# Expert token embedding, dilated attention and gated feed-forward tower with residuals

A Trainium2 kernel in raw Bass, and a series of changes to it. Each change is traced through the code, then its result is given.

The kernel streams 8192 tokens through the tower in 32 chunks of 256, as a software pipeline in which `run_steps` drives each engine's own `step` function and a lag selects the chunk that each piece of work handles. SP loads ids and weights and stores outputs, PE does the transposes and matmuls into the eight PSUM banks, ACT and DVE evacuate and transform them, and the pool does further work on SBUF data such as the output bias. The first ten and the last steps are unrolled and the middle is a hardware loop of four steps per trip; most SBUF buffers alternate by chunk parity or in fours. Bias setup, weight splitting and the clearing of `v_diag` run once, ahead of the first chunk's steps or woven into them. Only semaphore counts order the engines, and each wait names the count it needs.

## The inputs

The reference program's inputs, by name, type and shape:

~~~text
x: int32 [64, 128]
L0_tok_domain_map: int32 [50257]
L0_tok_emb_table: float32 [50257, 256]
L0_tok_W_exp: float32 [8, 32, 256]
L0_tok_W_proj: float32 [8, 256, 32]
L0_attn_beta: float32 [16]
L0_attn_Wq: float32 [256, 256]
L0_attn_bq: float32 [256]
L0_attn_Wk: float32 [256, 256]
L0_attn_bk: float32 [256]
L0_attn_Wv: float32 [256, 256]
L0_attn_bv: float32 [256]
L0_attn_Wo: float32 [256, 256]
L0_attn_bo: float32 [256]
L0_ffn_Wg: float32 [256, 8]
L0_ffn_bg: float32 [8]
L0_ffn_We: float32 [256, 256]
L0_ffn_be: float32 [256]
~~~

## The kernel

This version passes the check below. Parts that the changes do not touch are left out, as marked.

~~~python
import concourse.bass as bass
from concourse import mybir
from contextlib import ExitStack
FP32 = mybir.dt.float32
BF16 = mybir.dt.bfloat16
FP32R = mybir.dt.float32r
INT32 = mybir.dt.int32
ALU = mybir.AluOpType
ACT = mybir.ActivationFunctionType
AX = mybir.AxisListType
SEQ, BATCH = 64, 128
DIM = 256
VOCAB = 50257
N_DOM, EXPAND = 8, 32
HEADS, D_HEAD = 16, 16
DILATION = 4
N_EXP = 8
LN_EPS = 1e-5
TOKENS = SEQ * BATCH
TILE = 128
CHUNK = 2 * TILE
N_CHUNK = TOKENS // CHUNK
BLOCK = 32
BLOCKS = TILE // BLOCK
HALVES = DIM // 128
QUAD_HEADS = HEADS // 4
C_IDENT, C_MASK, C_SLOT, C_DOMAIN, C_END = 0, 128, 160, 164, 166
# ... lines 28 to 33 left out
IDS_LAG, LAST_LAG = -2, 5
LOOP_FROM, LOOP_TO = 10, 30
def run_steps(engine, step):
    def peeled(n):
        step(lambda lag: Chunk(n - lag) if 0 <= n - lag < N_CHUNK else None)
    for n in range(LOOP_FROM):
        peeled(n)
    with engine.Fori(0, (LOOP_TO - LOOP_FROM) // 4) as j:
        for s in range(4):
            step(lambda lag: Chunk(LOOP_FROM + s - lag, j))
    for n in range(LOOP_TO, N_CHUNK + LAST_LAG):
        peeled(n)
def is_first(c):
    return isinstance(c.k, int) and c.k == 0
def wait_past(engine, sem, count):
    if not isinstance(count, int) or count > 0:
        engine.wait_ge(sem, count)
def at_most_all(count, per_chunk=1):
    return min(count, per_chunk * N_CHUNK) if isinstance(count, int) else count
def build_lm_tower(nc, ids, domain_map, emb_table, w_exp, w_proj, wq, wk, wv, wo, bo, wg, bg, we, be,
                   columns, consts, out):
    ctx = ExitStack()
    with ctx:
        def sb(name, shape, dt=FP32):
            return ctx.enter_context(nc.sbuf_tensor(name, shape, dt))
        def sem(name):
            return ctx.enter_context(nc.semaphore(name))
        const_sb = sb("const_sb", [128, C_END])
        ident = const_sb[:, C_IDENT:C_IDENT + 128]
        causal = const_sb[:, C_MASK:C_MASK + BLOCK]
        slot_mask = const_sb[:, C_SLOT:C_SLOT + 4]
        row_domain = const_sb[:, C_DOMAIN:C_DOMAIN + 2]
        ident_bf = sb("ident_bf", [128, 128], BF16)
        ones_bf = sb("ones_bf", [128, 128], BF16)
        w_exp_sb = sb("w_exp_sb", [128, HALVES, DIM])
        w_proj_sb = sb("w_proj_sb", [128, HALVES, DIM])
        wq_sb = sb("wq_sb", [128, HALVES, DIM])
        wk_sb = sb("wk_sb", [128, HALVES, DIM])
        wv_sb = sb("wv_sb", [128, HALVES, DIM])
        wo_sb = sb("wo_sb", [128, HALVES, DIM])
        wf_sb = sb("wf_sb", [128, HALVES, DIM + N_EXP])
        columns_sb = sb("columns_sb", [128, 4, HALVES])
        bq_sb, bk_sb, bv_sb, beta_sb = (columns_sb[:, n, :] for n in range(4))
        q_scale = sb("q_scale", [128, HALVES])
        q_bias = sb("q_bias", [128, HALVES])
        N_BIAS = 2 * DIM + N_EXP
        parts_of = {name: [sb(f"{name}_{part}", [128, HALVES, width], FP32R) for part in ("hi", "lo")]
                    for name, width in (("w_exp", DIM), ("w_proj", DIM), ("wq", DIM), ("wk", DIM), ("wv", DIM), ("wo", DIM), ("wf", DIM + N_EXP))}
        bias_row = sb("bias_row", [1, N_BIAS])
        bias_rest = sb("bias_rest", [1, N_BIAS])
        bias_rest2 = sb("bias_rest2", [1, N_BIAS])
        bo_sb = sb("bo_sb", [128, DIM])
        bias_parts = sb("bias_parts", [128, N_BIAS], BF16)
        minus_half = sb("minus_half", [128, 2])
        minus_one = sb("minus_one", [128, 2])
        eps = sb("eps", [128, 2])
        def pair(name, shape, dt=FP32):
            return [sb(f"{name}{p}", shape, dt) for p in range(2)]
        id_sb = pair("id_sb", [128, 2], INT32)
        dom_int = pair("dom_int", [128, 2], INT32)
        dom_bf = pair("dom_bf", [128, 2], BF16)
        def four(name, shape, dt=FP32):
            return [sb(f"{name}{p}", shape, dt) for p in range(4)]
        base = pair("base", [128, 2, DIM])
        base_hi = pair("base_hi", [128, HALVES, CHUNK], FP32R)
        base_lo = pair("base_lo", [128, HALVES, CHUNK], FP32R)
        dom_row = pair("dom_row", [128, CHUNK])
        expert_t = pair("expert_t", [128, HALVES, CHUNK])
        expert_hi = pair("expert_hi", [128, HALVES, CHUNK], FP32R)
        expert_lo = pair("expert_lo", [128, HALVES, CHUNK], FP32R)
        h1 = four("h1", [128, 2, DIM])
        h1_bo = four("h1_bo", [128, 2, DIM])
        xn1 = pair("xn1", [128, 2, DIM])
        xn1_hi = pair("xn1_hi", [128, HALVES, CHUNK], FP32R)
        xn1_lo = pair("xn1_lo", [128, HALVES, CHUNK], FP32R)
        q_t = pair("q_t", [128, HALVES, CHUNK])
        k_t = pair("k_t", [128, HALVES, CHUNK])
        k_slots = pair("k_slots", [128, HALVES, 4, CHUNK])
        v_diag = pair("v_diag", [128, 2, BLOCKS, 4, D_HEAD + 1, 4])
        scores = pair("scores", [128, 16, BLOCK])
        shifted = pair("shifted", [128, 16, BLOCK])
        probs = pair("probs", [128, 16, BLOCK])
        probs_t = [[sb(f"probs_t{p}{t}", [128, 16, BLOCK]) for t in range(2)] for p in range(2)]
        score_max = pair("score_max", [128, 16])
        prob_inv = pair("prob_inv", [128, 2, HEADS])
        context = pair("context", [128, 2, HEADS, D_HEAD])
        ctx_hi = pair("ctx_hi", [128, HALVES, CHUNK], FP32R)
        ctx_lo = pair("ctx_lo", [128, HALVES, CHUNK], FP32R)
        h2 = four("h2", [128, 2, DIM])
        xn2 = pair("xn2", [128, 2, DIM])
        xn2_hi = pair("xn2_hi", [128, HALVES, CHUNK], FP32R)
        xn2_lo = pair("xn2_lo", [128, HALVES, CHUNK], FP32R)
        out_sb = pair("out_sb", [128, 2, DIM])
        gate_max = pair("gate_max", [128, 2])
        gate_shift = pair("gate_shift", [128, 2, N_EXP])
        gate_exp = pair("gate_exp", [128, 2, N_EXP])
        gate_sum = pair("gate_sum", [128, 2])
        gate_best = pair("gate_best", [128, 2])
        ln = []
        for w in (1, 2):
            ln.append(dict(
                raw=pair(f"ln{w}_raw", [128, 2, 6]), stat=pair(f"ln{w}_stat", [128, 2, 2]),
                var=pair(f"ln{w}_var", [128, 2]), rstd=pair(f"ln{w}_rstd", [128, 2]),
                mr=pair(f"ln{w}_mr", [128, 2]), shift=pair(f"ln{w}_shift", [128, 2])))
        ps = ctx.enter_context(nc.psum_tensor("ps", [128, 8, 512], FP32))
        def halves(bank):
            return ps[:, bank, :].rearrange("p (a n) -> p a n", a=2)
        ps_ctx = ps[:, 0:2, 0:HEADS * (D_HEAD + 1)].rearrange("p t (m e) -> p t m e", m=HEADS)
        ps_bo, ps_wo_bv = ps[:, 0, 0:DIM], ps[0:1, 1, 0:DIM]
        ps_ctx_t, ps_xn2_t = halves(0), halves(1)
        ps_base_t, ps_attn = halves(2), halves(2)
        ps_k = halves(3)
        ps_scores = [ps[:, bank, :].rearrange("p (m t) -> p m t", t=BLOCK) for bank in (3, 2)]
        ps_ffn = ps[:, 4:6, 0:DIM + N_EXP]
        ps_dom, ps_expert = ps[:, 4, 0:CHUNK], halves(5)
        ps_v = halves(6)
        ps_q, ps_xn1_t, ps_tok = halves(7), halves(7), halves(7)
        s_consts, s_wexp, s_wproj, s_qkvw, s_wof, s_rows, s_columns = (
            sem(n) for n in ("consts_in", "wexp_in", "wproj_in", "qkv_weights_in", "wo_wffn_in", "bias_rows_in",
                             "columns_in"))
        s_passed = sem("passed")
        s_setup_v, s_setup_g, s_setup_a, s_setup_p = (sem(n) for n in ("setup_vector", "setup_pool", "setup_act",
                                                                       "setup_pe"))
        v_diag_cleared, weights_hi, weights_lo = (sem(n) for n in ("v_diag_cleared", "weights_hi", "weights_lo"))
        ids_in, base_in, dom_in, out_stored = ([sem(f"{n}{p}") for p in range(2)]
                                               for n in ("ids_in", "base_in", "dom_in", "out_stored"))
        dom_cast = sem("dom_cast")
        base_turned, dom_spread, expert_done, tok_done, xn1_turned = (
            sem(n) for n in ("base_turned", "dom_spread", "expert_done", "tok_done", "xn1_turned"))
        q_done, k_done, v_done, ctx_done, ctx_turned, attn_done, xn2_turned, ffn_done = (
            sem(n) for n in ("q_done", "k_done", "v_done", "ctx_done", "ctx_turned", "attn_done", "xn2_turned",
                             "ffn_done"))
        scores_done, scores_masked, max_done, scores_shifted, exp_done, probs_turned = (
                [sem(f"{n}{t}") for t in range(2)]
                for n in ("scores_done", "scores_masked", "max_done", "scores_shifted", "exp_done",
                          "probs_turned"))
        base_hi_saved, dom_saved, expert_hi_saved, xn1_saved, xn1_hi_saved, k_saved, q_saved, v_saved, ctx_hi_saved, xn2_saved, \
            xn2_hi_saved, gate_exp_done = (
                sem(n) for n in ("base_hi_saved", "dom_saved", "expert_hi_saved", "xn1_saved", "xn1_hi_saved", "k_saved", "q_saved",
                                 "v_saved", "ctx_hi_saved", "xn2_saved", "xn2_hi_saved", "gate_exp_done"))
        base_lo_saved, expert_masked, h1_saved, xn1_lo_saved, k_spread, inv_done, ctx_saved, ctx_lo_saved, h2_saved, xn2_lo_saved, gate_max_done, \
            gate_shifted, gate_sum_done, gate_ready, out_saved = (
                sem(n) for n in ("base_lo_saved", "expert_masked", "h1_saved", "xn1_lo_saved", "k_spread", "inv_done", "ctx_saved", "ctx_lo_saved",
                                 "h2_saved", "xn2_lo_saved", "gate_max_done", "gate_shifted", "gate_sum_done",
                                 "gate_ready", "out_saved"))
        ln_raw = [sem(f"ln{w}_raw_done") for w in (1, 2)]
        ln_stat = [sem(f"ln{w}_stat_done") for w in (1, 2)]
# ... lines 181 to 185 left out
        def stand_alone(engine, c):
            if not isinstance(c.k, int):
                engine.sem_inc(s_passed, 1)
# ... lines 189 to 192 left out
        def _(sp):
            def load_ids(c):
                wait_past(sp, base_in[c.par], 32 * c.pair)
                wait_past(sp, dom_in[c.par], 32 * c.pair)
                stand_alone(sp, c)
                sp.dma_start(id_sb[c.par][:, :], ids_by_chunk[c.k]).then_inc(ids_in[c.par], 16)
            load_ids(Chunk(0))
            load_ids(Chunk(1))
            sp.dma_start(const_sb[:, :], consts).then_inc(s_consts, 16)
            sp.dma_start(columns_sb[:, :, :], columns).then_inc(s_columns, 16)
            sp.dma_start(w_exp_sb[:, :, :], w_exp.rearrange("(a p) m -> p a m", p=128)).then_inc(s_wexp, 16)
            sp.dma_start(w_proj_sb[:, :, :], w_proj.rearrange("(a p) m -> p a m", p=128)).then_inc(s_wproj, 16)
            sp.wait_ge(base_in[0], 32)
            for w, dst in ((wq, wq_sb), (wk, wk_sb), (wv, wv_sb)):
                sp.dma_start(dst[:, :, :], w.rearrange("(a p) m -> p a m", p=128)).then_inc(s_qkvw, 16)
            sp.dma_start(wo_sb[:, :, :], wo.rearrange("(a p) m -> p a m", p=128)).then_inc(s_wof, 16)
            sp.dma_start(wf_sb[:, :, 0:DIM], we.rearrange("(a p) m -> p a m", p=128)).then_inc(s_wof, 16)
            sp.dma_start(wf_sb[:, :, DIM:], wg.rearrange("(a p) m -> p a m", p=128)).then_inc(s_wof, 16)
            for b, at, n in ((bo, 0, DIM), (be, DIM, DIM), (bg, 2 * DIM, N_EXP)):
                sp.dma_start(bias_row[0:1, at:at + n], b.rearrange("(a n) -> a n", a=1)).then_inc(s_rows, 16)
            def step(chunk_of):
                if (c := chunk_of(IDS_LAG)) is not None:
                    load_ids(c)
                if (c := chunk_of(LAST_LAG)) is not None:
                    sp.wait_ge(out_saved, 2 * c.k + 2)
                    stand_alone(sp, c)
                    sp.dma_start(out_by_chunk[c.k], out_sb[c.par][:, :, :]).then_inc(out_stored[c.par], 16)
            run_steps(sp, step)
            for p in range(2):
                sp.wait_ge(out_stored[p], 16 * (N_CHUNK // 2))
        @block.gpsimd
        def _(pool):
# ... lines 225 to 263 left out
            def add_output_bias(c):
                pool.wait_ge(h1_saved, c.k + 1)
                if is_first(c):
                    pool.wait_ge(s_setup_a, 2)
                wait_past(pool, h2_saved, c.k - 3)
# ... lines 269 to 298 left out
        def _(act):
            act.wait_ge(s_columns, 16)
            act.activation(q_scale[:, :], beta_sb[:, :], ACT.Exp, scale=-1.0).then_inc(s_setup_a, 1)
            def round_weights(names, sbs, arrived, count):
                act.wait_ge(arrived, count)
                for name, w_sb in zip(names, sbs):
                    act.activation(parts_of[name][0][:, :, :], w_sb[:, :, :], ACT.Copy).then_inc(weights_hi, 1)
            round_weights(("w_exp",), (w_exp_sb,), s_wexp, 16)
            round_weights(("w_proj",), (w_proj_sb,), s_wproj, 16)
            def save_domains(c):
                act.wait_ge(dom_spread, c.k + 1)
                wait_past(act, expert_masked, c.k - 1)
                act.activation(dom_row[c.par][:, :], ps_dom, ACT.Copy).then_inc(dom_saved, 1)
# ... lines 312 to 319 left out
            def save_hi(c, psum, hi, produced, saved, used):
                act.wait_ge(produced, c.k + 1)
                wait_past(act, used, c.k - 1)
                act.activation(hi[c.par][:, :, :], psum, ACT.Copy).then_inc(saved, 1)
            def save_expert_hi(c):
                act.wait_ge(expert_masked, c.k + 1)
                wait_past(act, tok_done, c.k - 1)
                act.activation(expert_hi[c.par][:, :, :], expert_t[c.par][:, :, :], ACT.Copy)\
                   .then_inc(expert_hi_saved, 1)
            def save_output_bias():
                act.wait_ge(s_setup_p, 2)
                act.activation(bo_sb[:, :], ps_bo, ACT.Copy).then_inc(s_setup_a, 1)
            def gate_exponentials(c):
                act.wait_ge(gate_shifted, c.k + 1)
                wait_past(act, gate_sum_done, c.k - 1)
                act.activation(gate_exp[c.par][:, :, :], gate_shift[c.par][:, :, :], ACT.Exp)\
                   .then_inc(gate_exp_done, 1)
# ... lines 337 to 343 left out
            def save_q(c):
                act.wait_ge(q_done, c.k + 1)
                if is_first(c):
                    act.wait_ge(s_setup_v, 3)
                for t in range(2):
                    wait_past(act, scores_done[t], c.k - 1)
# ... lines 350 to 353 left out
            def save_v_diagonal(c):
                act.wait_ge(v_done, c.k + 1)
                wait_past(act, ctx_done, c.k - 1)
                if isinstance(c.k, int) and c.k < 2:
                    act.wait_ge(v_diag_cleared, 2 * c.k + 2)
                for b in range(BLOCKS):
                    for u in range(4):
                        last = act.activation(v_diag[c.par][32 * u:32 * u + 32, :, b, u, 0:D_HEAD, :],
                                              ps_v[32 * b:32 * b + 32, :, 64 * u:64 * u + 64]
                                              .rearrange("p t (d i) -> p t d i", i=4), ACT.Copy)
                last.then_inc(v_saved, 1)
            def exponentials(c, t):
                act.wait_ge(scores_shifted[t], c.k + 1)
                wait_past(act, probs_turned[t], c.k)
                act.activation(probs[t][:, :, :], shifted[t][:, :, :], ACT.Exp).then_inc(exp_done[t], 1)
            def step(chunk_of):
                if (c := chunk_of(5)) is not None:
                    normalise(1, c, h2[c.quad], xn2, xn2_saved, xn2_turned)
                if (c := chunk_of(2)) is not None:
                    save_k(c)
                if (c := chunk_of(0)) is not None:
                    save_hi(c, ps_base_t, base_hi, base_turned, base_hi_saved, expert_done)
                if (c := chunk_of(4)) is not None:
                    save_hi(c, ps_ctx_t, ctx_hi, ctx_turned, ctx_hi_saved, attn_done)
                if (c := chunk_of(0)) is not None:
                    save_domains(c)
                    if is_first(c):
                        round_weights(("wq", "wk", "wv"), (wq_sb, wk_sb, wv_sb), s_qkvw, 16 * 3)
                if (c := chunk_of(5)) is not None:
                    save_hi(c, ps_xn2_t, xn2_hi, xn2_turned, xn2_hi_saved, ffn_done)
                if (c := chunk_of(3)) is not None:
                    if is_first(c):
                        save_output_bias()
                    exponentials(c, 0)
                    exponentials(c, 1)
                if (c := chunk_of(2)) is not None:
                    save_q(c)
                if (c := chunk_of(1)) is not None:
                    normalise(0, c, h1[c.quad], xn1, xn1_saved, xn1_turned)
                if (c := chunk_of(0)) is not None:
                    save_expert_hi(c)
                if (c := chunk_of(1)) is not None:
                    save_hi(c, ps_xn1_t, xn1_hi, xn1_turned, xn1_hi_saved, v_done)
                if (c := chunk_of(2)) is not None:
                    save_v_diagonal(c)
                if (c := chunk_of(5)) is not None:
                    gate_exponentials(c)
                if (c := chunk_of(1)) is not None:
                    if is_first(c):
                        round_weights(("wo", "wf"), (wo_sb, wf_sb), s_wof, 16 * 3)
            run_steps(act, step)
        @block.vector
        def _(dve):
            dve.wait_ge(s_consts, 16)
            dve.tensor_copy(ident_bf[:, :], ident)
            dve.memset(ones_bf[:, :], 1.0)
            dve.memset(bias_parts[:, :], 0.0).then_inc(s_setup_v, 1)
            dve.wait_ge(s_setup_a, 1)
            dve.tensor_scalar(q_scale[:, :], q_scale[:, :], float(D_HEAD) ** -0.5, None, ALU.mult)\
               .then_inc(s_setup_v, 1)
            dve.wait_ge(s_setup_v, 2)
            dve.tensor_tensor(q_bias[:, :], bq_sb[:, :], q_scale[:, :], ALU.mult).then_inc(s_setup_v, 1)
            def split_biases():
                dve.wait_ge(s_setup_p, 1)
                dve.wait_ge(s_rows, 16 * 3)
                dve.tensor_tensor(bias_row[0:1, 0:DIM], ps_wo_bv, bias_row[0:1, 0:DIM], ALU.add)\
                   .then_inc(s_setup_v, 1)
                dve.wait_ge(s_setup_v, 4)
                dve.tensor_copy(bias_parts[0:1, :], bias_row[0:1, :]).then_inc(s_setup_v, 1)
                dve.wait_ge(s_setup_v, 5)
                dve.tensor_tensor(bias_rest[0:1, :], bias_row[0:1, :], bias_parts[0:1, :], ALU.subtract)\
                   .then_inc(s_setup_v, 1)
                dve.wait_ge(s_setup_v, 6)
                dve.tensor_copy(bias_parts[32:33, :], bias_rest[0:1, :])
                dve.tensor_copy(bias_row[0:1, :].bitcast(BF16)[:, 0:N_BIAS], bias_rest[0:1, :])\
                   .then_inc(s_setup_v, 1)
                dve.wait_ge(s_setup_v, 7)
                dve.tensor_tensor(bias_rest2[0:1, :], bias_rest[0:1, :],
                                  bias_row[0:1, :].bitcast(BF16)[:, 0:N_BIAS], ALU.subtract)\
                   .then_inc(s_setup_v, 1)
                dve.wait_ge(s_setup_v, 8)
                dve.tensor_copy(bias_parts[64:65, :], bias_rest2[0:1, :]).then_inc(s_setup_v, 1)
            def split_weights(names, sbs, done_before):
                for n, (name, w_sb) in enumerate(zip(names, sbs)):
                    hi, lo = parts_of[name]
                    dve.wait_ge(weights_hi, done_before + n + 1)
                    dve.tensor_tensor(lo[:, :, :], w_sb[:, :, :], hi[:, :, :].bitcast(FP32), ALU.subtract)\
                       .then_inc(weights_lo, 1)
            def clear_v_diagonal(p):
                dve.memset(v_diag[p][:, :, :, :, :, :], 0.0).then_inc(v_diag_cleared, 1)
                dve.wait_ge(v_diag_cleared, 2 * p + 1)
                for u in range(4):
                    last = dve.memset(v_diag[p][32 * u:32 * u + 32, :, :, u, D_HEAD, :], 1.0)
                last.then_inc(v_diag_cleared, 1)
# ... lines 448 to 454 left out
            def statistics(w, c, src):
                L, p = ln[w], c.par
                dve.wait_ge(h1_saved if w == 0 else h2_saved, c.k + 1)
                wait_past(dve, ln_shift[w], c.k - 1)
                for t in range(2):
                    last = dve.bn_stats(L["raw"][p][:, t, :], src[:, t, :])
                last.then_inc(ln_raw[w], 1)
                dve.wait_ge(ln_raw[w], c.k + 1)
                stand_alone(dve, c)
                for t in range(2):
                    last = dve.bn_aggr(L["stat"][p][:, t, :], L["raw"][p][:, t, :])
                last.then_inc(ln_stat[w], 1)
            def mask_experts(c):
                dve.wait_ge(expert_done, c.k + 1)
                dve.wait_ge(dom_saved, c.k + 1)
                wait_past(dve, expert_lo_saved, c.k - 1)
                for a in range(HALVES):
                    last = dve.scalar_tensor_tensor(expert_t[c.par][:, a, :], dom_row[c.par][:, :],
                                                    row_domain[:, a:a + 1], ps_expert[:, a, :],
                                                    ALU.is_equal, ALU.mult)
                last.then_inc(expert_masked, 1)
            def first_residual(c):
                dve.wait_ge(tok_done, c.k + 1)
                dve.wait_ge(base_in[c.par], 32 * c.pair + 32)
                wait_past(dve, xn1_saved, c.k - 3)
                wait_past(dve, h1_bo_saved, c.k - 3)
                dve.scalar_tensor_tensor(h1[c.quad][:, :, :], ps_tok, 0.1, base[c.par][:, :, :],
                                         ALU.mult, ALU.add).then_inc(h1_saved, 1)
            def second_residual(c):
                dve.wait_ge(attn_done, c.k + 1)
                dve.wait_ge(h1_bo_saved, c.k + 1)
                wait_past(dve, xn2_saved, c.k - 3)
                wait_past(dve, out_saved, 2 * c.k - 6)
                dve.tensor_tensor(h2[c.quad][:, :, :], ps_attn, h1_bo[c.quad][:, :, :], ALU.add)\
                   .then_inc(h2_saved, 1)
# ... lines 490 to 503 left out
            def take_max(c, t):
                dve.wait_ge(scores_masked[t], c.k + 1)
                dve.tensor_reduce(score_max[t][:, :], scores[t][:, :, :], AX.X, ALU.max)\
                   .then_inc(max_done[t], 1)
            def turn_probs(c, t):
                dve.wait_ge(exp_done[t], c.k + 1)
                wait_past(dve, ctx_done, c.k - 1)
                dve.transpose(probs_t[c.par][t][:, :, :], probs[t][:, :, :]).then_inc(probs_turned[t], 1)
# ... lines 512 to 531 left out
                dve.tensor_reduce(gate_sum[c.par][:, :], gate_exp[c.par][:, :, :], AX.X, ALU.add)\
                   .then_inc(gate_sum_done, 1)
                dve.wait_ge(gate_sum_done, c.k + 1)
                dve.reciprocal(gate_best[c.par][:, :], gate_sum[c.par][:, :]).then_inc(gate_ready, 1)
            def final_residual(c):
                dve.wait_ge(gate_ready, c.k + 1)
                wait_past(dve, out_stored[c.par], 16 * c.pair)
                for t in range(2):
                    dve.scalar_tensor_tensor(out_sb[c.par][:, t, :], ps_ffn[:, t, 0:DIM],
                                             gate_best[c.par][:, t:t + 1], h2[c.quad][:, t, :],
                                             ALU.mult, ALU.add).then_inc(out_saved, 1)
            def step(chunk_of):
                if (c := chunk_of(0)) is not None:
                    save_lo(c, ps_base_t, base_hi, base_lo, base_hi_saved, base_lo_saved, expert_done)
                if (c := chunk_of(4)) is not None:
                    save_lo(c, ps_ctx_t, ctx_hi, ctx_lo, ctx_hi_saved, ctx_lo_saved, attn_done)
                if (c := chunk_of(2)) is not None:
                    spread_k(c)
                if (c := chunk_of(3)) is not None:
                    turn_probs(c, 0)
                if (c := chunk_of(5)) is not None:
                    save_lo(c, ps_xn2_t, xn2_hi, xn2_lo, xn2_hi_saved, xn2_lo_saved, ffn_done)
                if (c := chunk_of(3)) is not None:
                    turn_probs(c, 1)
                if (c := chunk_of(0)) is not None:
                    if is_first(c):
                        split_weights(("w_proj",), (w_proj_sb,), 1)
                    mask_experts(c)
                    if is_first(c):
                        split_weights(("wq", "wk", "wv"), (wq_sb, wk_sb, wv_sb), 2)
                if (c := chunk_of(4)) is not None:
                    second_residual(c)
                if (c := chunk_of(2)) is not None:
                    mask_scores(c, 0)
                if (c := chunk_of(1)) is not None:
                    save_lo(c, ps_xn1_t, xn1_hi, xn1_lo, xn1_hi_saved, xn1_lo_saved, v_done)
                if (c := chunk_of(4)) is not None:
                    statistics(1, c, h2[c.quad])
                if (c := chunk_of(5)) is not None:
                    shift_gate(c)
                if (c := chunk_of(2)) is not None:
                    take_max(c, 0)
                if (c := chunk_of(5)) is not None:
                    best_probability(c)
                if (c := chunk_of(3)) is not None:
                    divide_context(c)
                if (c := chunk_of(2)) is not None:
                    mask_scores(c, 1)
                    take_max(c, 1)
                if (c := chunk_of(5)) is not None:
                    final_residual(c)
                if (c := chunk_of(0)) is not None:
                    first_residual(c)
                    statistics(0, c, h1[c.quad])
                if (c := chunk_of(1)) is not None:
                    if is_first(c):
                        clear_v_diagonal(1)
                if (c := chunk_of(2)) is not None:
                    if is_first(c):
                        split_weights(("wo", "wf"), (wo_sb, wf_sb), 5)
                        split_biases()
            run_steps(dve, step)
        @block.tensor
        def _(pe):
            def turn(src, dst, sem_done):
                for a in range(HALVES):
                    for t in range(2):
                        last = pe.transpose(dst[:, a, t * TILE:(t + 1) * TILE],
                                            src[:, t, a * 128:(a + 1) * 128], ident)
                last.then_inc(sem_done, 1)
            def features_out(dst, weight, src_hi, src_lo, sem_done):
                w_hi, w_lo = weight
                passes = ((w_hi, src_hi), (w_hi, src_lo), (w_lo, src_hi))
                for m in range(HALVES):
                    for a in range(HALVES):
                        for n, (w, src) in enumerate(passes):
                            last = pe.matmul(dst[:, m, :], w[:, a, m * 128:(m + 1) * 128], src[:, a, :],
                                             start=(a == 0 and n == 0), stop=(a == HALVES - 1 and n == 2))
                last.then_inc(sem_done, 1)
            def tokens_out(dst, weight, src_hi, src_lo, sem_done, bias=None):
                w_hi, w_lo = weight
                passes = ((src_hi, w_hi), (src_hi, w_lo), (src_lo, w_hi))
                for t in range(2):
                    for a in range(HALVES):
                        for n, (src, w) in enumerate(passes):
                            last = pe.matmul(dst[:, t, :], src[:, a, t * TILE:(t + 1) * TILE], w[:, a, :],
                                             start=(a == 0 and n == 0),
                                             stop=(a == HALVES - 1 and n == 2 and bias is None))
                    if bias is not None:
                        last = pe.matmul(dst[:, t, :], ones_bf[:, :], bias, start=False, stop=True)
                last.then_inc(sem_done, 1)
            def turn_base(c):
                if is_first(c):
                    pe.wait_ge(s_consts, 16)
                pe.wait_ge(base_in[c.par], 32 * c.pair + 32)
# ... lines 627 to 630 left out
            def spread_domains(c):
                if is_first(c):
                    pe.wait_ge(s_setup_v, 1)
                pe.wait_ge(dom_cast, c.k + 1)
                wait_past(pe, dom_saved, c.k)
                wait_past(pe, out_saved, 2 * c.k - 10)
                for t in range(2):
                    last = pe.matmul(ps_dom[:, t * TILE:(t + 1) * TILE],
                                     dom_bf[c.par][:, t:t + 1].to_broadcast([128, 128]), ident_bf[:, :],
                                     start=True, stop=True)
                last.then_inc(dom_spread, 1)
            def expert_product(c):
                if is_first(c):
                    pe.wait_ge(weights_lo, 1)
                pe.wait_ge(base_lo_saved, c.k + 1)
                wait_past(pe, expert_masked, c.k)
                wait_past(pe, out_saved, 2 * c.k - 10)
                features_out(ps_expert, parts_of["w_exp"], base_hi[c.par], base_lo[c.par], expert_done)
            def token_projection(c):
                if is_first(c):
                    pe.wait_ge(weights_lo, 2)
                pe.wait_ge(expert_lo_saved, c.k + 1)
                wait_past(pe, h1_saved, c.k)
                wait_past(pe, q_saved, c.k - 1)
                wait_past(pe, xn1_lo_saved, c.k)
                tokens_out(ps_tok, parts_of["w_proj"], expert_hi[c.par], expert_lo[c.par], tok_done)
            def turn_xn1(c):
                pe.wait_ge(xn1_saved, c.k + 1)
                wait_past(pe, xn1_lo_saved, c.k)
                wait_past(pe, q_saved, c.k)
                pe.wait_ge(h1_saved, c.k + 1)
                turn(xn1[c.par], ps_xn1_t, xn1_turned)
            def k_product(c):
                if is_first(c):
                    pe.wait_ge(weights_lo, 5)
                pe.wait_ge(xn1_lo_saved, c.k + 1)
                wait_past(pe, k_saved, c.k)
                wait_past(pe, scores_masked[0], c.k)
                features_out(ps_k, parts_of["wk"], xn1_hi[c.par], xn1_lo[c.par], k_done)
            def q_product(c):
                pe.wait_ge(xn1_lo_saved, c.k + 1)
                wait_past(pe, q_saved, c.k)
                pe.wait_ge(h1_saved, at_most_all(c.k + 2))
                features_out(ps_q, parts_of["wq"], xn1_hi[c.par], xn1_lo[c.par], q_done)
            def v_product(c):
                pe.wait_ge(xn1_lo_saved, c.k + 1)
                wait_past(pe, v_saved, c.k)
                tokens_out(ps_v, parts_of["wv"], xn1_hi[c.par], xn1_lo[c.par], v_done)
            def score_product(c, t):
                pe.wait_ge(q_saved, c.k + 1)
                pe.wait_ge(k_spread, c.k + 1)
                wait_past(pe, scores_masked[t], c.k)
                if t == 0:
                    pe.wait_ge(k_saved, c.k + 1)
                else:
                    pe.wait_ge(base_lo_saved, at_most_all(c.k + 3))
                    wait_past(pe, h2_saved, c.k - 1)
                stand_alone(pe, c)
                for b in range(BLOCKS):
                    cols = slice(t * TILE + b * BLOCK, t * TILE + (b + 1) * BLOCK)
                    for u in range(4):
                        rows = slice(64 * (u % 2), 64 * (u % 2) + 64)
                        last = pe.matmul(ps_scores[t][32 * u:32 * u + 32, 4 * b:4 * b + 4, :],
                                         q_t[c.par][rows, u // 2, cols],
                                         k_slots[c.par][rows, u // 2, :, cols], start=True, stop=True)
                last.then_inc(scores_done[t], 1)
            def context_product(c):
                if is_first(c):
                    pe.wait_ge(s_setup_a, 2)
                pe.wait_ge(v_saved, c.k + 1)
                for t in range(2):
                    pe.wait_ge(probs_turned[t], c.k + 1)
                wait_past(pe, ctx_saved, c.k)
                wait_past(pe, ctx_lo_saved, c.k)
                wait_past(pe, xn2_lo_saved, c.k - 1)
                for t in range(2):
                    for i in range(4):
                        for b in range(BLOCKS):
                            last = pe.matmul(ps_ctx[32 * b:32 * b + 32, t, 4 * i:4 * i + 4, :],
                                             probs_t[c.par][t][:, 4 * b + i, :],
                                             v_diag[c.par][:, t, b, :, :, i], start=True, stop=True)
                last.then_inc(ctx_done, 1)
            def turn_context(c):
                pe.wait_ge(ctx_saved, c.k + 1)
                wait_past(pe, ctx_lo_saved, c.k)
                turn(context[c.par][:, :, :, :].rearrange("p t m d -> p t (m d)"), ps_ctx_t, ctx_turned)
            def output_product(c):
                if is_first(c):
                    pe.wait_ge(weights_lo, 6)
                pe.wait_ge(ctx_lo_saved, c.k + 1)
# ... lines 721 to 729 left out
            def feed_forward(c):
                if is_first(c):
                    pe.wait_ge(weights_lo, 7)
                pe.wait_ge(xn2_lo_saved, c.k + 1)
                wait_past(pe, out_saved, 2 * c.k)
                pe.wait_ge(dom_saved, at_most_all(c.k + 6))
                pe.wait_ge(expert_masked, at_most_all(c.k + 6))
                tokens_out(ps_ffn, parts_of["wf"], xn2_hi[c.par], xn2_lo[c.par], ffn_done,
                           bias_parts[:, DIM:])
            def add_up_v_bias():
                pe.wait_ge(s_columns, 16)
                pe.wait_ge(s_wof, 16 * 3)
                for a in range(HALVES):
                    last = pe.matmul(ps_wo_bv, bv_sb[:, a:a + 1], wo_sb[:, a, :],
                                     start=(a == 0), stop=(a == HALVES - 1))
                last.then_inc(s_setup_p, 1)
            def spread_output_bias():
                pe.wait_ge(s_setup_v, 9)
                pe.matmul(ps_bo, ones_bf[:, :], bias_parts[:, 0:DIM], start=True, stop=True)\
                  .then_inc(s_setup_p, 1)
            def step(chunk_of):
                if (c := chunk_of(2)) is not None:
                    k_product(c)
                if (c := chunk_of(1)) is not None:
                    token_projection(c)
                if (c := chunk_of(4)) is not None:
                    turn_context(c)
                if (c := chunk_of(5)) is not None:
                    turn_xn2(c)
                if (c := chunk_of(0)) is not None:
                    turn_base(c)
                if (c := chunk_of(2)) is not None:
                    v_product(c)
                if (c := chunk_of(0)) is not None:
                    spread_domains(c)
                if (c := chunk_of(3)) is not None:
                    if is_first(c):
                        spread_output_bias()
                if (c := chunk_of(2)) is not None:
                    q_product(c)
                if (c := chunk_of(4)) is not None:
                    output_product(c)
                if (c := chunk_of(0)) is not None:
                    expert_product(c)
                if (c := chunk_of(2)) is not None:
                    score_product(c, 0)
                if (c := chunk_of(1)) is not None:
                    turn_xn1(c)
                if (c := chunk_of(5)) is not None:
                    feed_forward(c)
                if (c := chunk_of(3)) is not None:
                    context_product(c)
                if (c := chunk_of(2)) is not None:
                    score_product(c, 1)
                if (c := chunk_of(1)) is not None:
                    if is_first(c):
                        add_up_v_bias()
            run_steps(pe, step)
def lay_out_constants():
    import numpy as np
    c = np.zeros((128, C_END), np.float32)
    p = np.arange(128)
    c[:, C_IDENT:C_IDENT + 128] = np.eye(128)
    query, key = (p % BLOCK)[:, None], np.arange(BLOCK)[None, :]
    seen = (query // 16 == key // 16) & (key <= query)
    c[:, C_MASK:C_MASK + BLOCK] = np.where(seen, 0.0, -1e30)
    c[:, C_SLOT:C_SLOT + 4] = (p // D_HEAD % 4)[:, None] == np.arange(4)[None, :]
    c[:, C_DOMAIN:C_DOMAIN + 2] = (p[:, None] + 128 * np.arange(2)[None, :]) // EXPAND
    return c
def kernel(**inputs):
    import numpy as np
    import concourse.bacc as bacc
    from concourse.bass_utils import run_bass_kernel_spmd
    a = {k: np.asarray(v) for k, v in inputs.items()}
    order = a["x"].reshape(SEQ // DILATION, DILATION, BATCH).transpose(2, 1, 0).reshape(N_CHUNK, 2, 128)
    in_ctx_order = a["L0_attn_Wo"].T.reshape(4, 4, D_HEAD, DIM).transpose(1, 0, 2, 3).reshape(DIM, DIM)
    bv_in_ctx_order = a["L0_attn_bv"].reshape(4, 4, D_HEAD).transpose(1, 0, 2).reshape(DIM)
    wv_in_quad_order = a["L0_attn_Wv"].T.reshape(DIM, 4, 4, D_HEAD).transpose(0, 1, 3, 2).reshape(DIM, DIM)
    per_feature = [a["L0_attn_bq"], a["L0_attn_bk"], bv_in_ctx_order, np.repeat(a["L0_attn_beta"], D_HEAD)]
    arrays = {
        "ids": order.transpose(0, 2, 1).reshape(N_CHUNK * 128, 2),
        "domain_map": a["L0_tok_domain_map"].reshape(VOCAB, 1),
        "emb_table": a["L0_tok_emb_table"],
        "w_exp": a["L0_tok_W_exp"].reshape(DIM, DIM).T,
        "w_proj": a["L0_tok_W_proj"].transpose(0, 2, 1).reshape(DIM, DIM),
        "wq": a["L0_attn_Wq"].T, "wk": a["L0_attn_Wk"].T, "wv": wv_in_quad_order, "wo": in_ctx_order,
        "columns": np.stack([x.reshape(HALVES, 128).T for x in per_feature], 1),
        "bo": a["L0_attn_bo"],
# ... lines 818 to 822 left out
    args = {k: nc.dram_tensor(k, v.shape, mybir.dt.from_np(v.dtype), kind="ExternalInput").ap()
            for k, v in arrays.items()}
    out = nc.dram_tensor("out", (TOKENS, DIM), FP32, kind="ExternalOutput").ap()
# ... lines 826 to 830 left out
~~~

## The check

Each version is built for the chip and then run in the instruction-level simulator with its race detector on. The run must end, and the outputs must be finite and agree with the reference within bounds. A version can fail by a data race (a PSUM bank conflict among them), a semaphore race, a deadlock, NaN or inf, wrong values, a read of memory that it has not written, or a refusal by the build. The simulator fills memory that was never written with NaN and refuses most reads of bytes that still belong to an earlier tile.

## Change 1, to the kernel above

~~~diff
--- before.py
+++ after.py
@@ -382,8 +382,6 @@
                 if (c := chunk_of(5)) is not None:
                     save_hi(c, ps_xn2_t, xn2_hi, xn2_turned, xn2_hi_saved, ffn_done)
                 if (c := chunk_of(3)) is not None:
-                    if is_first(c):
-                        save_output_bias()
                     exponentials(c, 0)
                     exponentials(c, 1)
                 if (c := chunk_of(2)) is not None:
@@ -401,6 +399,7 @@
                 if (c := chunk_of(1)) is not None:
                     if is_first(c):
                         round_weights(("wo", "wf"), (wo_sb, wf_sb), s_wof, 16 * 3)
+                        save_output_bias()
             run_steps(act, step)
         @block.vector
         def _(dve):
@@ -559,6 +558,7 @@
                     mask_experts(c)
                     if is_first(c):
                         split_weights(("wq", "wk", "wv"), (wq_sb, wk_sb, wv_sb), 2)
+                        split_biases()
                 if (c := chunk_of(4)) is not None:
                     second_residual(c)
                 if (c := chunk_of(2)) is not None:
@@ -589,7 +589,6 @@
                 if (c := chunk_of(2)) is not None:
                     if is_first(c):
                         split_weights(("wo", "wf"), (wo_sb, wf_sb), 5)
-                        split_biases()
             run_steps(dve, step)
         @block.tensor
         def _(pe):
@@ -762,9 +761,6 @@
                     v_product(c)
                 if (c := chunk_of(0)) is not None:
                     spread_domains(c)
-                if (c := chunk_of(3)) is not None:
-                    if is_first(c):
-                        spread_output_bias()
                 if (c := chunk_of(2)) is not None:
                     q_product(c)
                 if (c := chunk_of(4)) is not None:
@@ -781,9 +777,12 @@
                     context_product(c)
                 if (c := chunk_of(2)) is not None:
                     score_product(c, 1)
-                if (c := chunk_of(1)) is not None:
+                if (c := chunk_of(0)) is not None:
                     if is_first(c):
                         add_up_v_bias()
+                if (c := chunk_of(1)) is not None:
+                    if is_first(c):
+                        spread_output_bias()
             run_steps(pe, step)
 def lay_out_constants():
     import numpy as np
~~~

The change moves `add_up_v_bias`, `split_biases`, `spread_output_bias` and `save_output_bias` to earlier steps on their engines. Two things are to be checked: whether the wait for `s_setup_p` at 1 in `split_biases` can be met without later DVE work, and whether `spread_output_bias` and `save_output_bias` get `s_setup_v` at 9 and `s_setup_p` at 2 without a cycle of waits.

PE's step 0 is now `turn_base`, `spread_domains`, `expert_product` and `add_up_v_bias`. DVE stands at `mask_experts` until `expert_done` is 1, and only then reaches `split_biases`. At that point PE has only `add_up_v_bias` left in the step, and its waits are for loads: `s_columns` at 16 and `s_wof` at 48. `s_setup_p` reaches 1 with no further DVE work.

`s_setup_v` is 3 after `q_bias`, and the six increments of `split_biases` take it to 9; its inner waits, 4 to 8, each follow the increment they ask for. In PE's step 1, the work ahead of `spread_output_bias` asks DVE for `weights_lo` 2, `base_lo_saved` 2, `expert_masked` 1 and `h1_saved` 1, and ACT for `dom_saved` 1 and `xn1_saved` 1. ACT raises both ahead of `save_output_bias`. ACT in turn asks for `dom_spread` 2, `expert_masked` 2 and `xn1_turned` 1, which rest on PE work ahead of `spread_output_bias`. What rests on the pool is no worse off: its block is untouched, and the kernel printed at the top raises `s_setup_a` to 2 only in ACT's step 3. The chain has no cycle, and `context_product` still waits for `s_setup_a` at 2 before it writes banks 0 and 1.

Verdict: it passes the check.

Result: the version passed the check.

## Change 2, to the kernel above

~~~diff
--- before.py
+++ after.py
@@ -583,10 +583,9 @@
                 if (c := chunk_of(0)) is not None:
                     first_residual(c)
                     statistics(0, c, h1[c.quad])
-                if (c := chunk_of(1)) is not None:
                     if is_first(c):
                         clear_v_diagonal(1)
-                if (c := chunk_of(2)) is not None:
+                if (c := chunk_of(1)) is not None:
                     if is_first(c):
                         split_weights(("wo", "wf"), (wo_sb, wf_sb), 5)
                         split_biases()
~~~

The change runs `clear_v_diagonal(1)`, the last `split_weights` and `split_biases` one step earlier on DVE. Two things are to be checked: whether `weights_hi` at 7 and `s_setup_p` at 1 are reached without DVE work queued behind those waits, and whether the counts of `v_diag_cleared` still tell `save_v_diagonal` that the buffer it writes has been cleared.

The moved split calls end DVE's step 1, behind `first_residual` for chunk 1, which waits for `tok_done` at 2. That count comes from `token_projection` in PE's step 2, after `add_up_v_bias` at the end of step 1. The Trainium skill's page "TensorE: Matmul & The Clock Gate" states that matmuls complete in program order, so `s_setup_p` is already 1. `weights_hi` 6 and 7 come from `round_weights` at the end of ACT's step 1. Ahead of it ACT asks for `dom_spread` 2, `xn1_turned` 1 and `expert_masked` 2, the last raised by `mask_experts` earlier in the same DVE step. No DVE work behind the waits is needed.

`clear_v_diagonal(1)` raises `v_diag_cleared` twice and waits for 3 between, so buffer 1 owns counts 3 and 4. It is the only such call in `step`, and nothing between its old and new places raises this semaphore, so the counts keep their meaning. `save_v_diagonal` asks for 2 for chunk 0 and 4 for chunk 1, and the count of 4 sits on the last memset of ones in `v_diag[1]`.

Verdict: it passes the check.

Result: the version passed the check.

## Change 3, on top of change 1

~~~diff
--- before.py
+++ after.py
@@ -399,6 +399,8 @@
                 if (c := chunk_of(1)) is not None:
                     if is_first(c):
                         round_weights(("wo", "wf"), (wo_sb, wf_sb), s_wof, 16 * 3)
+                if (c := chunk_of(2)) is not None:
+                    if is_first(c):
                         save_output_bias()
             run_steps(act, step)
         @block.vector
~~~

The change moves `save_output_bias` from the end of ACT's lag-1 step for the first chunk to the end of its lag-2 step. Two things are to be checked: whether ACT's work up to that call needs nothing queued behind the wait for `s_setup_a` at 2 in `add_output_bias`, and whether `ps_bo` stays intact in bank 0 until the copy into `bo_sb`.

`add_output_bias` waits for `s_setup_a` at 2 only for the first chunk, and the copy in `save_output_bias` raises it. The kernel printed at the top, given as passing, has that copy in ACT's lag-3 step, behind all of step 2 and behind `save_hi` and `save_domains` for chunk 3. The pool's block is untouched, so nothing ACT needs through step 2 can stand behind the pool's wait. The bias chain adds no such need: `s_setup_p` 2 comes from PE's step 1, on `s_setup_v` 9 from DVE's step 0, on `s_setup_p` 1 from PE's step 0, which waits for loads. The other waiter for 2, `context_product`, is in PE's step 3, while ACT's step 2 asks for counts such as `q_done` 1, `v_done` 1 and `xn1_turned` 2 from earlier steps.

Bank 0 is written by `spread_output_bias`, then by `context_product` through `ps_ctx`, then by `turn_context` in step 4. `context_product` for chunk 0 has `pe.wait_ge(s_setup_a, 2)`, and the copy's completion raises that count, so `ps_bo` is intact when it is read.

Verdict: it passes the check.

Result: the version passed the check.

## Change 4, on top of change 3

~~~diff
--- before.py
+++ after.py
@@ -86,6 +86,7 @@
         bias_parts = sb("bias_parts", [128, N_BIAS], BF16)
         minus_half = sb("minus_half", [128, 2])
         minus_one = sb("minus_one", [128, 2])
+        one = sb("one", [128, 2])
         eps = sb("eps", [128, 2])
         def pair(name, shape, dt=FP32):
             return [sb(f"{name}{p}", shape, dt) for p in range(2)]
@@ -139,7 +140,7 @@
         def halves(bank):
             return ps[:, bank, :].rearrange("p (a n) -> p a n", a=2)
         ps_ctx = ps[:, 0:2, 0:HEADS * (D_HEAD + 1)].rearrange("p t (m e) -> p t m e", m=HEADS)
-        ps_bo, ps_wo_bv = ps[:, 0, 0:DIM], ps[0:1, 1, 0:DIM]
+        ps_bo = ps[:, 0, 0:DIM]
         ps_ctx_t, ps_xn2_t = halves(0), halves(1)
         ps_base_t, ps_attn = halves(2), halves(2)
         ps_k = halves(3)
@@ -147,6 +148,7 @@
         ps_ffn = ps[:, 4:6, 0:DIM + N_EXP]
         ps_dom, ps_expert = ps[:, 4, 0:CHUNK], halves(5)
         ps_v = halves(6)
+        ps_wo_bv = ps[0:1, 6, 0:DIM]
         ps_q, ps_xn1_t, ps_tok = halves(7), halves(7), halves(7)
         s_consts, s_wexp, s_wproj, s_qkvw, s_wof, s_rows, s_columns = (
             sem(n) for n in ("consts_in", "wexp_in", "wproj_in", "qkv_weights_in", "wo_wffn_in", "bias_rows_in",
@@ -560,7 +562,6 @@
                     mask_experts(c)
                     if is_first(c):
                         split_weights(("wq", "wk", "wv"), (wq_sb, wk_sb, wv_sb), 2)
-                        split_biases()
                 if (c := chunk_of(4)) is not None:
                     second_residual(c)
                 if (c := chunk_of(2)) is not None:
@@ -585,12 +586,12 @@
                 if (c := chunk_of(0)) is not None:
                     first_residual(c)
                     statistics(0, c, h1[c.quad])
-                if (c := chunk_of(1)) is not None:
                     if is_first(c):
                         clear_v_diagonal(1)
-                if (c := chunk_of(2)) is not None:
+                if (c := chunk_of(1)) is not None:
                     if is_first(c):
                         split_weights(("wo", "wf"), (wo_sb, wf_sb), 5)
+                        split_biases()
             run_steps(dve, step)
         @block.tensor
         def _(pe):
@@ -674,6 +675,8 @@
                 pe.wait_ge(h1_saved, at_most_all(c.k + 2))
                 features_out(ps_q, parts_of["wq"], xn1_hi[c.par], xn1_lo[c.par], q_done)
             def v_product(c):
+                if is_first(c):
+                    pe.wait_ge(s_setup_v, 4)
                 pe.wait_ge(xn1_lo_saved, c.k + 1)
                 wait_past(pe, v_saved, c.k)
                 tokens_out(ps_v, parts_of["wv"], xn1_hi[c.par], xn1_lo[c.par], v_done)
@@ -779,10 +782,10 @@
                     context_product(c)
                 if (c := chunk_of(2)) is not None:
                     score_product(c, 1)
-                if (c := chunk_of(0)) is not None:
+                if (c := chunk_of(1)) is not None:
                     if is_first(c):
                         add_up_v_bias()
-                if (c := chunk_of(1)) is not None:
+                if (c := chunk_of(2)) is not None:
                     if is_first(c):
                         spread_output_bias()
             run_steps(pe, step)
~~~

The change puts `ps_wo_bv` in bank 6, makes the first `v_product` wait for `s_setup_v` at 4, reschedules the bias setup and `clear_v_diagonal(1)`, and allocates `one`. Two things are to be checked: whether `v_product`'s new wait protects the read of `ps_wo_bv` and can be met, and whether `save_output_bias` gets `s_setup_p` at 2 without later ACT work.

`s_setup_v` is 3 after `q_bias`; the fourth increment sits on the `tensor_tensor` that reads `ps_wo_bv`. `v_product` for chunk 0 waits for 4, so bank 6 is rewritten only after that read. DVE gets there at the end of step 1. It needs `tok_done` 2 from `token_projection`, which stands ahead of `v_product` in PE's step 2, `s_setup_p` 1 from PE's step 1, and `weights_hi` 7 from ACT's step 1, which asks PE for `dom_spread` 2 and `xn1_turned` 1. None of this is behind `v_product`.

`spread_output_bias` ends PE's step 2 and waits for `s_setup_v` at 9, the last increment of the same `split_biases`. PE's step 2 asks ACT for `k_saved` 1, `q_saved` 1, `dom_saved` 2 and `xn1_saved` 2, and through `base_lo_saved` 3 for the base `save_hi` of chunk 2. All stand in ACT's program before `save_output_bias`, so `s_setup_p` reaches 2. `context_product` waits for `s_setup_a` at 2 before it reuses bank 0, and `one` has no reader or writer.

Verdict: it passes the check.

Result: the version passed the check.
